# A change to a kernel

A Trainium2 kernel in Tile for eight cores. Each change is traced through the code before it is run; then its result is given, and at the end why.

## The inputs

From the reference program:

~~~python
kernel_name = 'mk_sandwich_d1_jaxref_r8_8caa69'
~~~

The reference program's inputs, by name, type and shape, before any split over the cores:

~~~text
L0_attn_x: bfloat16 [16, 256, 128]
L0_attn_fw_in_w: bfloat16 [512, 128]
L0_attn_fw_conv_w: bfloat16 [256, 1, 4]
L0_attn_fw_conv_b: bfloat16 [256]
L0_attn_fw_xproj_w: bfloat16 [40, 256]
L0_attn_fw_dt_w: bfloat16 [256, 8]
L0_attn_fw_dt_b: bfloat16 [256]
L0_attn_fw_Alog: bfloat16 [256, 16]
L0_attn_fw_Dp: bfloat16 [256]
L0_attn_fw_out_w: bfloat16 [128, 256]
L0_attn_bw_in_w: bfloat16 [512, 128]
L0_attn_bw_conv_w: bfloat16 [256, 1, 4]
L0_attn_bw_conv_b: bfloat16 [256]
L0_attn_bw_xproj_w: bfloat16 [40, 256]
L0_attn_bw_dt_w: bfloat16 [256, 8]
L0_attn_bw_dt_b: bfloat16 [256]
L0_attn_bw_Alog: bfloat16 [256, 16]
L0_attn_bw_Dp: bfloat16 [256]
L0_attn_bw_out_w: bfloat16 [128, 256]
L0_attn_proj_w: bfloat16 [128, 256]
L0_attn_proj_b: bfloat16 [128]
L0_attn_ln_w: bfloat16 [128]
L0_attn_ln_b: bfloat16 [128]
L0_ffn_w1_w: bfloat16 [512, 128]
L0_ffn_w1_s: bfloat16 [512]
L0_ffn_w2_w: bfloat16 [512, 128]
L0_ffn_w2_s: bfloat16 [512]
L0_ffn_h1_w: bfloat16 [512, 512]
L0_ffn_h1_s: bfloat16 [512]
L0_ffn_h2_w: bfloat16 [512, 512]
L0_ffn_h2_s: bfloat16 [512]
L0_ffn_w3_w: bfloat16 [128, 512]
L0_ffn_w3_s: bfloat16 [128]
~~~

## The kernel

This version passes the check below.

~~~python
import numpy as np
import concourse.bass as bass
from concourse import mybir
AF = mybir.ActivationFunctionType
ALU = mybir.AluOpType
BF = mybir.dt.bfloat16
F32 = mybir.dt.float32
EPS = 1e-5
def input_shard_spec():
    return {"L0_attn_x": (("core_a", "core_b", "hbm"), None, None)}
def kernel(tc, ins, outs):
    from contextlib import ExitStack
    with ExitStack() as es:
        es.enter_context(tc.manual_schedule(engines={mybir.EngineType.Activation, mybir.EngineType.DVE, mybir.EngineType.Pool, mybir.EngineType.PE}))
        body(tc, ins, outs, es)
def body(tc, ins, outs, es):
    nc = tc.nc
    out = outs[0]
    V, S, G, T = nc.vector, nc.scalar, nc.gpsimd, nc.tensor
    A = lambda k: ins["L0_attn_" + k]
    W = lambda k: ins["L0_ffn_" + k]
    DIRS = ("fw", "bw")
    cp = es.enter_context(tc.sbuf_pool(name="cst", bufs=1))
    wp = es.enter_context(tc.sbuf_pool(name="wrk", bufs=2))
    pp = es.enter_context(tc.psum_pool(name="ps", bufs=2))
    dp = es.enter_context(tc.tile_pool(name="dr", bufs=1, space=bass.MemoryType.DRAM))
    def ct(shape, dt, name):
        return cp.tile(shape, dt, name=name)
    x = ct([128, 2, 2, 128], BF, "x")
    ident = ct([128, 128], BF, "ident")
    inw, convw, cvec, alog, xpw, dtw, outw = {}, {}, {}, {}, {}, {}, {}
    for d in DIRS:
        inw[d] = ct([128, 4, 128], BF, "inw" + d)
        convw[d] = ct([128, 2, 4], BF, "convw" + d)
        cvec[d] = ct([128, 3, 2], BF, "cvec" + d)
        xpw[d] = ct([40, 256], BF, "xpw" + d)
        dtw[d] = ct([128, 2, 8], BF, "dtw" + d)
        alog[d] = ct([128, 2, 16], BF, "alog" + d)
        outw[d] = ct([128, 256], BF, "outw" + d)
    def ld(eng, dst, src):
        eng.dma_start(out=dst, in_=src)
    def load(d, what, eng=None):
        eng = eng or nc.sync
        if what == "convw":
            ld(eng, convw[d][:], A(d + "_conv_w")[:, :, :].rearrange("(h p) o k -> p h (o k)", p=128))
        elif what == "inw":
            ld(eng, inw[d][:, 0:2], A(d + "_in_w")[0:256, :].rearrange("(b p) i -> p b i", p=128))
        elif what == "inz":
            ld(eng, inw[d][:, 2:4], A(d + "_in_w")[256:512, :].rearrange("(b p) i -> p b i", p=128))
        elif what == "alog":
            ld(eng, alog[d][:], A(d + "_Alog")[:, :].rearrange("(h p) n -> p h n", p=128))
        elif what == "xpw":
            ld(eng, xpw[d][:], A(d + "_xproj_w")[:, :])
        elif what == "dtw":
            ld(eng, dtw[d][:], A(d + "_dt_w")[:, :].rearrange("(h p) r -> p h r", p=128))
        else:
            for j, nm in enumerate(("_conv_b", "_dt_b", "_Dp")):
                ld(eng, cvec[d][:, j, :], A(d + nm)[:].rearrange("(h p) -> p h", p=128))
    spm = tc.manual_schedule(engines={mybir.EngineType.SP})
    spm.__enter__()
    load("fw", "inw", nc.scalar)
    load("fw", "convw")
    ld(nc.sync, x[:, 0], A("x")[0, :, :].rearrange("(p t) d -> p t d", t=2))
    ld(nc.sync, x[:, 1], A("x")[1, :, :].rearrange("(t p) d -> p t d", t=2))
    load("fw", "alog")
    load("fw", "xpw")
    load("fw", "dtw")
    load("fw", "cvec")
    load("bw", "convw")
    load("bw", "inw")
    load("bw", "inz")
    load("fw", "inz")
    load("bw", "xpw")
    load("bw", "dtw")
    load("bw", "cvec")
    load("bw", "alog")
    one = ct([128, 1], F32, "one")
    junk = ct([128, 1], F32, "junk")
    wz = ct([128, 256], F32, "wz")
    mhalf = ct([128, 4], F32, "mhalf")
    ones1 = ct([1, 128], BF, "ones1")
    xT = ct([128, 2, 262], BF, "xT")
    Ebw = ct([128, 4, 128, 16], BF, "Ebw")
    Ed = dp.tile([4, 128, 2048], BF, name="Ed")
    Ed2 = dp.tile([4, 128, 1024], BF, name="Ed2")
    mask = ct([128, 128, 4], BF, "mask")
    NB = 8
    dAt = [ct([128, 2, 4, 256], F32, f"dA{i}") for i in range(4)]
    dA = [dAt[i // 2][:, i % 2] for i in range(NB)]
    V.memset(one[:], 1.0)
    V.memset(wz[:], 0.0)
    V.memset(mhalf[:], -0.5)
    V.memset(xT[:, :, 0:3], 0.0)
    V.memset(xT[:, :, 259:262], 0.0)
    V.memset(ones1[:], 1.0)
    V.memset(Ebw[:, 0], 0.0)
    wzb = wz[:].bitcast(BF)
    S.activation(junk[:], one[:], AF.Exp)
    G.memset(ident[:], 0.0)
    G.affine_select(out=ident[:], in_=ident[:], compare_op=ALU.not_equal, fill=1.0, base=0,
                    pattern=[[-1, 128]], channel_multiplier=1)
    G.tensor_copy(mask[:], ident[:].unsqueeze(2).broadcast_to([128, 128, 4]))
    for a in dA:
        G.memset(a[:, :, 0:1], 0.0)
    def warm(k, n=512, tag="y"):
        for _ in range(k):
            pj = pp.tile([128, 512], F32, name="pj", tag=tag)
            T.matmul(pj[:, :n], lhsT=wzb[:, :128], rhs=wzb[:, :n], start=True, stop=True)
    def rstd_of(mv, k, nm):
        ve = wp.tile([128, k], F32, name="ve", tag="ve")
        V.tensor_scalar_add(ve[:], mv[:, :, 1], EPS)
        rs = wp.tile([128, k], F32, name="rs", tag="rs" + nm)
        G.tensor_tensor(rs[:], ve[:], mhalf[:, :k], ALU.pow)
        return rs
    def stats(srcs, nm):
        k = len(srcs)
        mv = wp.tile([128, k, 2], F32, name="mv", tag="mv" + nm)
        for i, s_ in enumerate(srcs):
            st = wp.tile([128, 6], F32, name="st", tag="st", bufs=4)
            V.bn_stats(st[:], s_)
            V.bn_aggr(mv[:, i, :], st[:])
        return mv, rstd_of(mv, k, nm)
    def tok(s, t):
        return slice(t, 256, 2) if s == 0 else slice(t * 128, (t + 1) * 128)
    dtTs = {}
    cvf, negA, WK, WZ, xpT, WcT, dks = {}, {}, {}, {}, {}, {}, {}
    def prep_a(d):
        na = ct([128, 2, 16], F32, "na" + d)
        S.activation(na[:], alog[d][:], AF.Exp)
        negA[d] = ct([128, 2, 16], F32, "negA" + d)
        G.tensor_scalar(negA[d][:], na[:], -1.0, 0.0, ALU.mult, ALU.add)
    def prep_c(d):
        cvf[d] = ct([128, 3, 2], F32, "cvf" + d)
        G.tensor_copy(cvf[d][:], cvec[d][:])
    def prep_dk(d, h, eng):
        dk = wp.tile([128, 4, 128], BF, name="dk", tag="dk")
        eng.tensor_tensor(dk[:], ident[:].unsqueeze(1).broadcast_to([128, 4, 128]),
                          convw[d][:, h, :].unsqueeze(2).broadcast_to([128, 4, 128]), ALU.mult)
        dks[d, h] = dk
    def prep_w(d, h, evac, tag):
        if d not in WK:
            WK[d] = ct([128, 2, 4, 128], BF, "WK" + d)
        pw = pp.tile([128, 4, 128], F32, name="pw", tag=tag)
        T.matmul(pw[:], lhsT=inw[d][:, h, :], rhs=dks[d, h][:], start=True, stop=True)
        evac(WK[d][:, h], pw[:])
    def prep_x0(d, e1, e2, tag="m"):
        pz = pp.tile([128, 128 + 512], BF, name="pz", tag=tag)
        for h in range(2):
            T.transpose(pz[:8, 128 + h * 128:256 + h * 128], dtw[d][:, h, :], ident[:])
        for h in range(2):
            T.transpose(pz[:, h * 40:h * 40 + 40], xpw[d][:, h * 128:(h + 1) * 128], ident[:40, :40])
        dtT = ct([8, 256], BF, "dtT" + d)
        e1(dtT[:], pz[:8, 128:384])
        xpT[d] = ct([128, 2, 40], BF, "xpT" + d)
        e2(xpT[d][:], pz[:, 0:80].rearrange("p (h c) -> p h c", h=2))
        dtTs[d] = dtT
    def prep_x1(d, tag="m"):
        dtT = dtTs[d]
        pc = pp.tile([128, 2, 256], F32, name="pc", tag=tag)
        for h in range(2):
            T.matmul(pc[:, h, :], lhsT=xpw[d][0:8, h * 128:(h + 1) * 128], rhs=dtT[:], start=True, stop=True)
        WcT[d] = ct([128, 2, 256], BF, "WcT" + d)
        return pc
    def prep_z(d, evac, tag="m"):
        pz = pp.tile([128, 2, 128], BF, name="pzz", tag=tag)
        for h in range(2):
            T.transpose(pz[:, h, :], inw[d][:, 2 + h, :], ident[:])
        WZ[d] = ct([128, 2, 128], BF, "WZ" + d)
        evac(WZ[d][:], pz[:])
    u, zs, delta, Cb, duT = {}, {}, {}, {}, {}
    def conv(d, h, tag):
        pu = pp.tile([128, 2, 256], F32, name="pu", tag=tag)
        for k in range(4):
            o = k if d == "fw" else 6 - k
            T.matmul(pu[:], lhsT=WK[d][:, h, k, :], rhs=xT[:, :, o:o + 256], start=(k == 0), stop=(k == 3))
        return pu
    def usilu(d, h, pu):
        u[d, h] = ct([128, 2, 256], BF, f"u{d}{h}")
        S.activation(u[d, h][:], pu[:], AF.Silu, bias=cvf[d][:, 0, h:h + 1])
    def zproj(d, h, tag):
        pz = pp.tile([128, 2, 256], F32, name="pzp", tag=tag)
        T.matmul(pz[:], lhsT=WZ[d][:, h, :], rhs=xT[:, :, 3:259], start=True, stop=True)
        return pz
    def zsilu(d, h, pz):
        zs[d, h] = ct([128, 2, 256], BF, f"zs{d}{h}")
        S.activation(zs[d, h][:], pz[:], AF.Silu)
    def bproj(d, tag):
        pb = pp.tile([128, 4, 16], F32, name="pb", tag=tag)
        for i in range(4):
            s, t = divmod(i, 2)
            for h in range(2):
                T.matmul(pb[:, i, :], lhsT=u[d, h][:, s, t * 128:(t + 1) * 128], rhs=xpT[d][:, h, 8:24], start=(h == 0), stop=(h == 1))
        bt = ct([128, 4, 16], BF, "bt" + d)
        V.tensor_copy(bt[:], pb[:])
        return bt
    def cproj(d, evac):
        pc = pp.tile([128, 512], F32, name="pC", tag="m")
        for h in range(2):
            T.matmul(pc[:16, :], lhsT=xpT[d][:, h, 24:40], rhs=u[d, h][:], start=(h == 0), stop=(h == 1))
        cs = ct([16, 512], BF, "cs" + d)
        evac(cs[:], pc[:16, :])
        cd = dp.tile([16, 512], BF, name="cd" + d)
        nc.sync.dma_start(out=cd[:], in_=cs[:])
        Cb[d] = ct([128, 16, 512], BF, "Cb" + d)
        return cd
    def cload(d, cd, q):
        nc.sync.dma_start(out=Cb[d][:, q * 4:q * 4 + 4, :], in_=cd[q * 4:q * 4 + 4, :].unsqueeze(0).broadcast_to([128, 4, 512]))
    def ediag(bt):
        ed = Ed[:]
        nc.sync.dma_start(out=bass.AP(ed.tensor, ed.offset, [[2064, 128], [128 * 2048, 4], [1, 16]]), in_=bt[:])
    def dproj(d, h, tag):
        pd = pp.tile([128, 512], F32, name="pd", tag=tag)
        for h2 in range(2):
            T.matmul(pd[:], lhsT=WcT[d][:, h2, h * 128:(h + 1) * 128], rhs=u[d, h2][:], start=(h2 == 0), stop=(h2 == 1))
        return pd
    def dsoft(d, h, pd):
        delta[d, h] = ct([128, 2, 256], F32, f"delta{d}{h}")
        S.activation(delta[d, h][:].rearrange("p s l -> p (s l)"), pd[:], AF.Softplus, bias=cvf[d][:, 1, h:h + 1])
    def du_mul(d, h):
        du = wp.tile([128, 2, 256], BF, name="du", tag="du", bufs=2)
        V.tensor_mul(du[:], delta[d, h][:], u[d, h][:])
        return du
    def du_tr(d, h, du, evac, tag):
        pt = pp.tile([128, 4, 128], BF, name="pt", tag=tag)
        for i in range(4):
            s, t = divmod(i, 2)
            T.transpose(pt[:, i, :], du[:, s, t * 128:(t + 1) * 128], ident[:])
        duT[d, h] = ct([128, 4, 128], BF, f"duT{d}{h}")
        evac(duT[d, h][:], pt[:])
    DpD = {}
    def prep_dp(d):
        DpD[d] = ct([128, 2, 128], BF, "DpD" + d)
        for h in range(2):
            G.tensor_scalar(DpD[d][:, h, :], ident[:], cvf[d][:, 2, h:h + 1], 0.0, ALU.mult, ALU.add)
    def table(f):
        S.activation(junk[:], one[:], f)
    VC, SC = V.tensor_copy, S.copy
    warm(7)
    def ln1_n(s):
        mv, rs = ms[s]
        xns[s] = []
        for t in range(2):
            xn = wp.tile([128, 128], BF, name="xn", tag="xn", bufs=4)
            V.tensor_scalar(xn[:], x[:, s, t, :], mv[:, t, 0:1], rs[:, t:t + 1], ALU.subtract, ALU.mult)
            xns[s].append(xn)
    def ln1_t(s):
        pT = pp.tile([128, 2, 128], BF, name="pT", tag="m")
        for t in range(2):
            T.transpose(pT[:, t, :], xns[s][t][:], ident[:])
        xns[s] = pT
    def ln1_e(s):
        pT = xns[s]
        if s == 0:
            VC(xT[:, s, 3:259].rearrange("i (p t) -> i t p", t=2), pT[:])
        else:
            VC(xT[:, s, 3:259], pT[:].rearrange("i t p -> i (t p)"))
    def conv_s(d, s, h):
        for k in range(4):
            o = k if d == "fw" else 6 - k
            T.matmul(pus[h][:, s, :], lhsT=WK[d][:, h, k, :], rhs=xT[:, s, o:o + 256], start=(k == 0), stop=(k == 3),
                     skip_group_check=True)
    prep_dk("fw", 0, V)
    prep_dk("fw", 1, G)
    ms = [stats([x[:, s, t, :] for t in range(2)], "l1") for s in range(2)]
    prep_w("fw", 0, SC, "dbu")
    prep_w("fw", 1, SC, "dbu")
    prep_a("fw")
    table(AF.Silu)
    prep_c("fw")
    prep_x0("fw", VC, VC)
    pcw = prep_x1("fw")
    SC(WcT["fw"][:], pcw[:])
    xns = {}
    ln1_n(0)
    ln1_t(0)
    ln1_n(1)
    ln1_t(1)
    ln1_e(0)
    ln1_e(1)
    pus = [pp.tile([128, 2, 256], F32, name="pu", tag="dbu") for h in range(2)]
    for h in range(2):
        for sq in range(2):
            conv_s("fw", sq, h)
    for h in range(2):
        usilu("fw", h, pus[h])
    prep_dk("bw", 0, G)
    prep_dk("bw", 1, G)
    prep_c("bw")
    prep_dp("fw")
    prep_w("bw", 0, VC, "y")
    prep_w("bw", 1, VC, "y")
    table(AF.Softplus)
    pd = [dproj("fw", 0, "m")]
    bt = bproj("fw", "y")
    pd.append(dproj("fw", 1, "dbu"))
    for h in range(2):
        dsoft("fw", h, pd[h])
    Efw = wp.tile([128, 4096], BF, name="Efw", tag="ea", bufs=1)[:].rearrange("p (q i l n) -> p q i l n", q=2, i=4, n=4)
    Efw2 = wp.tile([128, 4096], BF, name="Efw2", tag="eb", bufs=1)[:].rearrange("p (i l n) -> p i l n", i=4, n=8)
    def efw(eng, q, a=0, b=4):
        eng.tensor_tensor(Efw[:, q, :, :, a:b], mask[:, :, a:b].unsqueeze(1).broadcast_to([128, 4, 128, b - a]),
                          bt[:, :, q * 4 + a:q * 4 + b].unsqueeze(2).broadcast_to([128, 4, 128, b - a]), ALU.mult)
    for i in range(4):
        nc.sync.dma_start(out=Ed2[i], in_=Ebw[:, 0, :64, :].rearrange("p l n -> p (l n)"))
    cdf = cproj("fw", VC)
    cload("fw", cdf, 0)
    ed2 = Ed2[:]
    nc.sync.dma_start(out=bass.AP(ed2.tensor, ed2.offset, [[1032, 128], [128 * 1024, 4], [1, 8]]), in_=bt[:, :, 8:16])
    cload("fw", cdf, 1)
    nc.sync.dma_start(out=Efw2.rearrange("p i l n -> p i (l n)"), in_=Ed2[:].rearrange("i p c -> p i c"))
    cload("fw", cdf, 2)
    cload("fw", cdf, 3)
    for i in range(4):
        nc.sync.dma_start(out=Ed[i], in_=Ebw[:, 0].rearrange("p l n -> p (l n)"))
    table(AF.Exp)
    efw(G, 1)
    ex = {}
    ex["u0"] = conv("bw", 0, "m")
    du0 = du_mul("fw", 0)
    efw(V, 0)
    du_tr("fw", 0, du0, VC, "y")
    prep_dp("bw")
    for d in DIRS:
        ld(nc.sync, outw[d][:], A(d + "_out_w")[:, :])
    projw = ct([128, 256], BF, "projw")
    ld(nc.sync, projw[:], A("proj_w")[:, :])
    projb = ct([1, 128], BF, "projb")
    ld(nc.sync, projb[:], A("proj_b")[:].unsqueeze(0))
    lnwb = ct([128, 2, 128], BF, "lnwb")
    ld(nc.sync, lnwb[:, 0, :], A("ln_w")[:].unsqueeze(0).broadcast_to([128, 128]))
    ld(nc.sync, lnwb[:, 1, :], A("ln_b")[:].unsqueeze(0).broadcast_to([128, 128]))
    w12 = ct([128, 2, 4, 128], BF, "w12")
    h12 = wp.tile([128, 2, 4, 512], BF, name="h12", tag="big", bufs=1)
    w3 = ct([128, 512], BF, "w3")
    sv = ct([128, 4, 4], BF, "sv")
    s3 = ct([128, 1], BF, "s3")
    for j, nm in enumerate(("w1", "w2")):
        ld(nc.sync, w12[:, j], W(nm + "_w")[:, :].rearrange("(b p) i -> p b i", p=128))
    for j, nm in enumerate(("h1", "h2")):
        ld(nc.sync, h12[:, j], W(nm + "_w")[:, :].rearrange("(b p) i -> p b i", p=128))
    ld(nc.sync, w3[:], W("w3_w")[:, :])
    for j, nm in enumerate(("w1", "w2", "h1", "h2")):
        ld(nc.sync, sv[:, j, :], W(nm + "_s")[:].rearrange("(b p) -> p b", p=128))
    ld(nc.sync, s3[:], W("w3_s")[:].unsqueeze(1))
    spm.__exit__(None, None, None)
    prT = ct([128, 2, 128], BF, "prT")
    prS = ct([128, 128], BF, "prS")
    Wo = {}
    svf = ct([128, 4, 4], F32, "svf")
    w12T = ct([128, 2, 4, 128], BF, "w12T")
    h12T = ct([128, 2, 4, 512], BF, "h12T")
    w3T = ct([128, 4, 128], BF, "w3T")
    def wt(p4, dst, nm):
        p = pp.tile([128, 4, 128], BF, name="p" + nm, tag="m")
        for b, src in enumerate(p4):
            T.transpose(p[:, b, :], src, ident[:])
        S.copy(dst, p[:, :len(p4), :])
    def prep_pr():
        wt([projw[:, i * 128:(i + 1) * 128] for i in range(2)], prT[:], "pr")
        G.tensor_add(prS[:], prT[:, 0, :], prT[:, 1, :])
    def prep_o(i):
        d = DIRS[i]
        pw = pp.tile([128, 2, 128], F32, name="pwo", tag="m")
        for h in range(2):
            T.matmul(pw[:, h, :], lhsT=outw[d][:, h * 128:(h + 1) * 128], rhs=prT[:, i, :], start=True, stop=True)
        Wo[d] = ct([128, 2, 128], BF, "Wo" + d)
        S.copy(Wo[d][:], pw[:])
    def prep_s():
        G.tensor_copy(svf[:], sv[:])
        G.tensor_scalar(svf[:, 0, :], svf[:, 0, :], 0.5, 0.0, ALU.mult, ALU.add)
        G.tensor_tensor(svf[:, 1, :], svf[:, 1, :], svf[:, 0, :], ALU.mult)
        s3f = ct([128, 1], F32, "s3f")
        G.tensor_copy(s3f[:], s3[:])
        G.tensor_scalar(w3[:], w3[:], s3f[:], 0.0, ALU.mult, ALU.add)
        for b in range(4):
            G.tensor_scalar(w12[:, 1, b, :], w12[:, 1, b, :], svf[:, 1, b:b + 1], 0.0, ALU.mult, ALU.add)
    def ffn_w(i):
        if i < 2:
            wt([w12[:, i, b, :] for b in range(4)], w12T[:, i], "w12")
        elif i < 10:
            j, kb = divmod(i - 2, 4)
            wt([h12[:, j, b, kb * 128:(kb + 1) * 128] for b in range(4)], h12T[:, j, kb, :].rearrange("p (b o) -> p b o", b=4), "h12")
        else:
            wt([w3[:, b * 128:(b + 1) * 128] for b in range(4)], w3T[:], "w3")
    yps, yg, pbs, hhs, gs = {}, {}, {}, {}, {}
    chunks = [("fw", 0, h, c) for h in range(2) for c in range(8)] + \
             [("bw", 0, h, c) for h in range(2) for c in range(4)] + \
             [("hf", t, h, c) for t in (1, 0) for h in range(2) for c in range(2)]
    LAST = len(chunks) - 1
    def exps(i):
        d, s, h, c = chunks[i]
        a = dA[i % NB]
        if d == "fw":
            av = a.rearrange("p (s n) l -> p s n l", s=2)
            for n in range(2):
                S.activation(av[:, :, n, 1:256], delta[d, h][:, :, 1:256], AF.Exp, scale=negA[d][:, h, c * 2 + n:c * 2 + n + 1])
        else:
            if chunks[i - NB][0] == "fw":
                G.memset(a[:, :, 255:256], 0.0)
            for n in range(4):
                S.activation(a[:, n, 0:255], delta[d, h][:, s, 0:255], AF.Exp, scale=negA[d][:, h, c * 4 + n:c * 4 + n + 1])
    def pair_view(k):
        return dAt[k][:].rearrange("p u n l -> p u (n l)").rearrange("p u (n l) -> p u n l", l=128)
    def exps_pair(k):
        h, c = divmod(k, 2)
        av = pair_view(k)
        for n in range(8):
            S.activation(av[:, :, n, :], delta["bw", h][:, 1, :].rearrange("p (u l) -> p u l", u=2), AF.Exp,
                         scale=negA["bw"][:, h, c * 8 + n:c * 8 + n + 1])
        G.memset(av[:, 1, :, 127:128], 0.0)
    carry = {}
    def carry_in(k):
        av = pair_view(k)
        cy = wp.tile([128, 8], BF, name="cy", tag="cy", bufs=2)
        G.tensor_tensor(cy[:], av[:, 0, :, 127], hhs[24 + k][:].rearrange("p (n l) -> p n l", l=128)[:, :, 0], ALU.mult)
        G.memset(av[:, 0, :, 127:128], 0.0)
        carry[k] = cy
    def da_of(i):
        if i < 24:
            return dA[i % NB].rearrange("p n l -> p (n l)")
        return dAt[(i - 24) % 4][:, 1 if i < 28 else 0].rearrange("p n l -> p (n l)")
    def dbu(i, fill=True):
        d, s, h, c = chunks[i]
        if d == "fw":
            pb = pp.tile([128, 2, 2, 256], F32, name="pbu", tag="dbu")
            n0 = c * 2
            for s in range(2):
                for t in range(2):
                    e = Efw[:, n0 // 4, s * 2 + t, :, n0 % 4:n0 % 4 + 2] if n0 < 8 else Efw2[:, s * 2 + t, :, n0 - 8:n0 - 6]
                    T.matmul(pb[:, s, :, t * 128:(t + 1) * 128], lhsT=duT[d, h][:, s * 2 + t, :],
                             rhs=e.rearrange("p l n -> p n l"), start=(t == 0), stop=(t == 1), skip_group_check=True)
            pbs[i] = pb[:].rearrange("p s n l -> p (s n l)")
        elif d == "hf":
            pb = pp.tile([128, 8, 128], F32, name="pbu", tag="dbu")
            for n2 in range(2):
                n = c * 8 + n2 * 4
                T.matmul(pb[:, n2 * 4:n2 * 4 + 4, :], lhsT=duT["bw", h][:, 2 + s, :],
                         rhs=Ebw[:, 2 + s, :, n:n + 4].rearrange("p l n -> p n l"), start=True, stop=(s == 1), skip_group_check=True)
                if s == 0:
                    T.matmul(pb[:, n2 * 4:n2 * 4 + 4, 127], lhsT=ident[:], rhs=carry[i - 28][:, n2 * 4:n2 * 4 + 4],
                             start=False, stop=True, skip_group_check=True)
            pbs[i] = pb[:].rearrange("p n l -> p (n l)")
        else:
            pb = pp.tile([128, 4, 256], F32, name="pbu", tag="dbu")
            for n2 in range(2):
                n = c * 4 + n2 * 2
                for t in range(2):
                    T.matmul(pb[:, n2 * 2:n2 * 2 + 2, t * 128:(t + 1) * 128], lhsT=duT[d, h][:, s * 2 + t, :],
                             rhs=Ebw[:, s * 2 + t, :, n:n + 2].rearrange("p l n -> p n l"), start=(t == 0), stop=(t == 1),
                             skip_group_check=True)
            pbs[i] = pb[:].rearrange("p n l -> p (n l)")
    def scan(i, a=0, b=1024):
        d = chunks[i][0]
        if i not in hhs:
            hhs[i] = wp.tile([128, 1024], BF, name="hh", tag="hh", bufs=4)
        hh = hhs[i][:, a:b]
        av, bv = da_of(i)[:, a:b], pbs[i][:, a:b]
        if d == "fw":
            V.tensor_tensor_scan(hh, av, bv, 0.0, ALU.mult, ALU.add)
        else:
            V.tensor_tensor_scan(hh[:, ::-1], av[:, ::-1], bv[:, ::-1], 0.0, ALU.mult, ALU.add)
    def cmul(i, eng=None, n0=0, n1=8):
        eng = eng or G
        d, s, h, c = chunks[i]
        if i not in gs:
            gs[i] = wp.tile([128, 1024], BF, name="g", tag="g", bufs=4)
        g = gs[i][:]
        if d == "fw":
            eng.tensor_tensor(g.rearrange("p (s n l) -> p s n l", s=2, n=2), hhs[i][:].rearrange("p (s n l) -> p s n l", s=2, n=2),
                              Cb[d][:, c * 2:c * 2 + 2, :].rearrange("p n (s l) -> p s n l", s=2), ALU.mult)
        elif d == "bw":
            eng.tensor_tensor(g.rearrange("p (n l) -> p n l", n=4), hhs[i][:].rearrange("p (n l) -> p n l", n=4),
                              Cb[d][:, c * 4:c * 4 + 4, 0:256], ALU.mult)
        else:
            eng.tensor_tensor(g.rearrange("p (n l) -> p n l", n=8)[:, n0:n1, :], hhs[i][:].rearrange("p (n l) -> p n l", n=8)[:, n0:n1, :],
                              Cb["bw"][:, c * 8 + n0:c * 8 + n1, 256 + s * 128:384 + s * 128], ALU.mult)
    def yacc(i, n0=0, n1=8):
        d, s, h, c = chunks[i]
        key = (d, s, h)
        if c == 0 and n0 == 0:
            yp = yps[key] = pp.tile([128, 512], F32, name="yp", tag="y")
            if d == "fw":
                T.matmul(yp[:], lhsT=DpD[d][:, h, :], rhs=u[d, h][:], start=True, stop=False)
            elif d == "bw":
                T.matmul(yp[:, :256], lhsT=DpD[d][:, h, :], rhs=u[d, h][:, s, :], start=True, stop=False)
            else:
                T.matmul(yp[:, :128], lhsT=DpD["bw"][:, h, :], rhs=u["bw", h][:, 1, s * 128:(s + 1) * 128], start=True, stop=False)
        yp = yps[key]
        g = gs[i][:]
        if d == "fw":
            gv = g.rearrange("p (s n l) -> p s n l", s=2, n=2)
            for n in range(2):
                T.matmul(yp[:], lhsT=ident[:], rhs=gv[:, :, n, :], start=False, stop=(c == 7 and n == 1))
        elif d == "bw":
            for n in range(4):
                T.matmul(yp[:, :256], lhsT=ident[:], rhs=g[:, n * 256:(n + 1) * 256], start=False, stop=(c == 3 and n == 3))
        else:
            for n in range(n0, n1):
                T.matmul(yp[:, :128], lhsT=ident[:], rhs=g[:, n * 128:(n + 1) * 128], start=False, stop=(c == 1 and n == 7))
    def ygate(i):
        d, s, h, c = chunks[i]
        if d == "fw" and c == 7:
            yg[d, h] = ct([128, 2, 256], BF, f"yg{d}{h}")
            V.tensor_mul(yg[d, h][:], yps[d, s, h][:].rearrange("p (s l) -> p s l", s=2), zs[d, h][:])
        elif d == "bw" and c == 3:
            yg[d, s, h] = ct([128, 256], BF, f"yg{d}{s}{h}")
            V.tensor_mul(yg[d, s, h][:], yps[d, s, h][:, :256], zs[d, h][:, s, :])
        elif d == "hf" and c == 1:
            if s == 1:
                yg["bw", 1, h] = ct([128, 256], BF, f"ygb1{h}")
            V.tensor_mul(yg["bw", 1, h][:, s * 128:(s + 1) * 128], yps[d, s, h][:, :128], zs["bw", h][:, 1, s * 128:(s + 1) * 128])
    class Post:
        def __init__(self, s, ts, nm, tag):
            self.s, self.ts, self.nm, self.tag = s, ts, nm, tag
            self.k = len(ts)
            self.N = 128 * self.k
        def ps(self, shape, dt, name, tag=None):
            return pp.tile(shape, dt, name=name, tag=tag or self.tag)
        def sb(self, shape, dt, name):
            return wp.tile(shape, dt, name=name, tag=name + self.nm, bufs=1)
        def stats(self, f, nm):
            self.mv, self.rs = stats([f(i) for i in range(self.k)], nm + self.nm)
        def po_a(self, tag=None):
            s = self.s
            self.po = po = self.ps([128, self.k, 128], F32, "po", tag)
            for i, t in enumerate(self.ts):
                T.matmul(po[:, i, :], lhsT=ones1[:], rhs=projb[:], start=(i == 0), stop=False, skip_group_check=True)
                T.matmul(po[:, i, :], lhsT=xT[:, s, 3:259][:, tok(s, t)], rhs=prS[:], start=False, stop=False, skip_group_check=True)
                for h in range(2):
                    T.matmul(po[:, i, :], lhsT=yg["fw", h][:, s, tok(s, t)], rhs=Wo["fw"][:, h, :], start=False, stop=False, skip_group_check=True)
                T.matmul(po[:, i, :], lhsT=yg["bw", s, 0][:, tok(s, t)], rhs=Wo["bw"][:, 0, :], start=False, stop=False, skip_group_check=True)
        def po_b(self):
            s, po = self.s, self.po
            for i, t in enumerate(self.ts):
                T.matmul(po[:, i, :], lhsT=yg["bw", s, 1][:, tok(s, t)], rhs=Wo["bw"][:, 1, :], start=False, stop=(i == self.k - 1), skip_group_check=True)
        def ln_a(self):
            po = self.po
            self.stats(lambda i: po[:, i, :], "p1")
            self.t0 = self.sb([128, self.k, 128], F32, "t0")
            for i in range(self.k):
                V.scalar_tensor_tensor(self.t0[:, i, :], po[:, i, :], self.mv[:, i, 0:1], lnwb[:, 0, :], ALU.subtract, ALU.mult)
        def ln_b(self):
            t1 = self.t1 = self.sb([128, self.k, 128], F32, "t1")
            for i in range(self.k):
                V.scalar_tensor_tensor(t1[:, i, :], self.t0[:, i, :], self.rs[:, i:i + 1], lnwb[:, 1, :], ALU.mult, ALU.add)
            self.stats(lambda i: t1[:, i, :], "p2")
            for i in range(self.k):
                V.tensor_scalar(t1[:, i, :], t1[:, i, :], self.mv[:, i, 0:1], 0.0, ALU.subtract, ALU.add)
        def ln_c(self):
            x2 = self.x2 = self.sb([128, self.k, 128], F32, "x2")
            for i, t in enumerate(self.ts):
                V.scalar_tensor_tensor(x2[:, i, :], self.t1[:, i, :], self.rs[:, i:i + 1], x[:, self.s, t, :], ALU.mult, ALU.add)
            self.stats(lambda i: x2[:, i, :], "p3")
        def ln_d(self, evac):
            pT = self.ps([128, self.N], BF, "pT2")
            for i in range(self.k):
                xn = wp.tile([128, 128], BF, name="xn2", tag="xn", bufs=4)
                V.tensor_scalar(xn[:], self.x2[:, i, :], self.mv[:, i, 0:1], self.rs[:, i:i + 1], ALU.subtract, ALU.mult)
                T.transpose(pT[:, i * 128:(i + 1) * 128], xn[:], ident[:])
            self.xT2 = self.sb([128, self.N], BF, "xn2T")
            evac(self.xT2[:], pT[:])
            if self.s == 0:
                hb = wp.tile([128, 4096], BF, name="hba", tag="ea", bufs=1)[:, :3072]
            else:
                if "hb" not in yg:
                    yg["hb"] = wp.tile([128, 4096], BF, name="hbb", tag="eb", bufs=1)
                hb = yg["hb"][:, self.ts[0] * 2048:self.ts[0] * 2048 + 1536]
            self.hT, self.g0, self.g1 = [hb[:, a * 4 * self.N:(a + 1) * 4 * self.N].rearrange("p (j n) -> p j n", j=4) for a in range(3)]
            self.gl = {}
        def glu_mm(self, j):
            pa = self.ps([128, 2, self.N], F32, "pa")
            for i in range(2):
                T.matmul(pa[:, i, :], lhsT=w12T[:, i, j, :], rhs=self.xT2[:], start=True, stop=True)
            th = wp.tile([128, self.N], F32, name="th", tag="th" + self.nm, bufs=2)
            S.activation(th[:], pa[:, 0, :], AF.Tanh, scale=svf[:, 0, j:j + 1])
            self.gl[j] = pa, th
        def glu_v(self, j):
            pa, th = self.gl[j]
            sa = wp.tile([128, self.N], F32, name="sa", tag="sa" + self.nm, bufs=2)
            V.scalar_tensor_tensor(sa[:], th[:], 1.0, pa[:, 0, :], ALU.add, ALU.mult)
            V.tensor_mul(self.hT[:, j, :], pa[:, 1, :], sa[:])
        def hid(self, l, js):
            cur, nx = (self.hT, self.g0) if l == 0 else (self.g0, self.g1)
            for j in js:
                pg = self.ps([128, self.N], F32, "pg")
                for k in range(4):
                    T.matmul(pg[:], lhsT=h12T[:, l, k, j * 128:(j + 1) * 128], rhs=cur[:, k, :], start=(k == 0), stop=(k == 3))
                S.activation(nx[:, j, :], pg[:], AF.Gelu, scale=svf[:, 2 + l, j:j + 1])
        def fin_a(self):
            self.po = po = self.ps([128, self.k, 128], F32, "po3")
            for i in range(self.k):
                for k in range(4):
                    T.matmul(po[:, i, :], lhsT=self.g1[:, k, i * 128:(i + 1) * 128], rhs=w3T[:, k, :], start=(k == 0), stop=(k == 3))
            self.stats(lambda i: po[:, i, :], "p4")
            self.y = self.sb([128, self.k, 128], F32, "t0")
            for i in range(self.k):
                V.tensor_scalar(self.y[:, i, :], po[:, i, :], self.mv[:, i, 0:1], 0.0, ALU.subtract, ALU.add)
        def fin_b(self):
            self.ob = self.sb([128, self.N], BF, "ob")
            for i in range(self.k):
                V.scalar_tensor_tensor(self.ob[:, i * 128:(i + 1) * 128], self.y[:, i, :], self.rs[:, i:i + 1], self.x2[:, i, :], ALU.mult, ALU.add)
        def gather(self):
            s = self.s
            if "ev" not in yg:
                yg["ev"] = wp.tile([128, 4 * 8 * 128], BF, name="ev", tag="big", bufs=1)
            o = 0 if s == 0 else 2048 + self.ts[0] * 1024
            ev = yg["ev"][:, o:o + 8 * self.N].rearrange("p (r f) -> p r f", r=8)
            with tc.collective(replica_groups=[list(range(8))], shared_outs=[ev], sems=1) as cc:
                (recv,) = cc.sems
                inc = cc.remote_dma_broadcast_einops(ev, self.ob[:], remote_sem=recv, repeat="R p f -> S p R f")
                cc.wait_inc(recv, inc, acquire=[ev])
            if s == 0:
                nc.sync.dma_start(out=out[:, :, :].rearrange("(r s) (p t) d -> s p r (t d)", s=2, t=2)[0], in_=ev)
            else:
                nc.sync.dma_start(out=out[:, :, :].rearrange("(r s) (t p) d -> s t p r d", s=2, t=2)[1, self.ts[0]], in_=ev)
    P0, PU, PL = Post(0, (0, 1), "a", "m"), Post(1, (1,), "b", "m"), Post(1, (0,), "c", "dbu")
    def slot(i):
        if i == 0:
            ex["du"] = du_mul("fw", 1)
            du_tr("fw", 1, ex["du"], SC, "y")
            pcw = prep_x1("bw", "y")
            SC(WcT["bw"][:], pcw[:])
            prep_a("bw")
        elif i == 4:
            ex["z0"] = zproj("fw", 0, "y")
            table(AF.Silu)
            usilu("bw", 0, ex["u0"])
            usilu("bw", 1, ex["u1"])
            zsilu("fw", 0, ex["z0"])
        elif i == 5:
            zsilu("fw", 1, zproj("fw", 1, "m"))
            zsilu("bw", 0, zproj("bw", 0, "m"))
            zsilu("bw", 1, zproj("bw", 1, "y"))
            table(AF.Softplus)
        elif i == 7:
            for h in range(2):
                dsoft("bw", h, dproj("bw", h, "m"))
            table(AF.Exp)
        elif i == 8:
            btb = bproj("bw", "m")
            ediag(btb)
            nc.sync.dma_start(out=Ebw[:].rearrange("p i l n -> p i (l n)"), in_=Ed[:].rearrange("i p c -> p i c"))
        elif i == 9:
            cdb = cproj("bw", SC)
            for q in range(4):
                cload("bw", cdb, q)
        elif i in (10, 11):
            du_tr("bw", i - 10, du_mul("bw", i - 10), SC, "m")
            if i == 11:
                prep_s()
        elif i == 12:
            prep_pr()
        elif i in (13, 14):
            prep_o(i - 13)
        elif 15 <= i <= 24:
            ffn_w(i - 15)
        if i == 25:
            ffn_w(10)
            P0.po_a()
            P0.po_b()
            P0.ln_a()
        elif i == 26:
            P0.ln_b()
        elif i == 27:
            P0.ln_c()
            table(AF.Gelu)
        elif i == 28:
            P0.ln_d(SC)
            P0.glu_mm(0)
            P0.glu_mm(1)
        elif i == 29:
            P0.glu_v(0)
            P0.glu_v(1)
            P0.glu_mm(2)
            P0.glu_mm(3)
        elif i == 30:
            P0.glu_v(2)
            P0.glu_v(3)
            PU.po_a()
            PU.po_b()
            PU.ln_a()
            P0.hid(0, [0, 1])
        elif i == 31:
            PU.ln_b()
            P0.hid(0, [2, 3])
    ne = ny = 0
    upto = {0: 5, 1: 7, 2: 9, 3: 10, 4: 10, 5: 10, 6: 10, 7: 10}
    ne = 0
    for _ in range(3):
        exps(ne)
        ne += 1
    dbu(0)
    ex["u1"] = conv("bw", 1, "m")
    prep_z("fw", SC, "y")
    prep_z("bw", SC, "y")
    prep_x0("bw", SC, SC, "y")
    for i in range(LAST + 1):
        if i < LAST:
            dbu(i + 1)
        if i < LAST:
            scan(i)
        else:
            scan(i, 512, 1024)
            scan(i, 0, 512)
        while ne < min(upto.get(i, i + 5), 24):
            exps(ne)
            ne += 1
        if i in (17, 19, 21, 23):
            exps_pair((i - 17) // 2)
        if 25 <= i <= 28:
            carry_in(i - 25)
        if i < LAST:
            cmul(i)
        lag = 3 if i < 23 else 2
        while ny <= i - lag:
            yacc(ny)
            ygate(ny)
            ny += 1
        slot(i)
    cmul(LAST, G, 4, 8)
    cmul(LAST, V, 0, 4)
    PL.po_a("y")
    yacc(LAST - 1)
    yacc(LAST, 0, 8)
    PU.ln_c()
    ygate(LAST)
    PL.po_b()
    PL.ln_a()
    PU.ln_d(SC)
    PL.ln_b()
    for j in range(4):
        PU.glu_mm(j)
        PU.glu_v(j)
    PL.ln_c()
    P0.hid(1, [0, 1, 2, 3])
    PL.ln_d(VC)
    for j in range(4):
        PL.glu_mm(j)
        PL.glu_v(j)
    PU.hid(0, [0, 1, 2, 3])
    P0.fin_a()
    PL.hid(0, [0, 1, 2, 3])
    P0.fin_b()
    P0.gather()
    PU.hid(1, [0, 1, 2, 3])
    PL.hid(1, [0, 1, 2, 3])
    PU.fin_a()
    PU.fin_b()
    PU.gather()
    PL.fin_a()
    PL.fin_b()
    PL.gather()
~~~

## The check

Each version is built for the chip and then run in the instruction-level simulator with its race detector on. The run must end, and the outputs must be finite and agree with the reference within bounds. A version can fail by a data race, a semaphore race, a deadlock, NaN or inf, wrong values, a read of memory that it has not written, or a refusal by the build. The simulator fills memory that was never written with NaN and refuses most reads of bytes that still belong to an earlier tile. Tile gives a tile its slot at its first write; tiles of one tag take their slots in the order in which the code first writes them, while other ready work may be reordered; a deadlock over slots is found when the kernel is built. The race detector takes semaphore waits and drains, with what follows from them, as order. Queue order serves between TensorE's matmuls and transposes, except in the row-tile case below; on another engine it does not order a compute instruction's write after an earlier compute instruction's read, whatever the distance. It also counts as data races, when nothing orders them, two engines on one PSUM bank and 32-partition quadrant, reads included; two matmuls from different row tiles of one tiling mode into one bank and quadrant; and two Pool instructions in which different Q7 cores both read or both write the same 16 partitions, the cores being counted from each operand's start partition. A wait on an engine's compute instruction covers its earlier compute instructions. Most reads of SBUF or PSUM bytes last written under another tensor's name are refused, padding included.

## Change 1, to the kernel above

~~~diff
--- before.py
+++ after.py
@@ -395,8 +395,6 @@
             for n in range(2):
                 S.activation(av[:, :, n, 1:256], delta[d, h][:, :, 1:256], AF.Exp, scale=negA[d][:, h, c * 2 + n:c * 2 + n + 1])
         else:
-            if chunks[i - NB][0] == "fw":
-                G.memset(a[:, :, 255:256], 0.0)
             for n in range(4):
                 S.activation(a[:, n, 0:255], delta[d, h][:, s, 0:255], AF.Exp, scale=negA[d][:, h, c * 4 + n:c * 4 + n + 1])
     def pair_view(k):
@@ -407,7 +405,13 @@
         for n in range(8):
             S.activation(av[:, :, n, :], delta["bw", h][:, 1, :].rearrange("p (u l) -> p u l", u=2), AF.Exp,
                          scale=negA["bw"][:, h, c * 8 + n:c * 8 + n + 1])
-        G.memset(av[:, 1, :, 127:128], 0.0)
+    def resets(i):
+        if i >= 28 or chunks[i][0] == "fw":
+            return
+        if chunks[i][0] == "bw":
+            G.memset(dA[i % NB][:, :, 255:256], 0.0)
+        else:
+            G.memset(pair_view(i - 24)[:, 1, :, 127:128], 0.0)
     carry = {}
     def carry_in(k):
         av = pair_view(k)
@@ -496,7 +500,7 @@
                 T.matmul(yp[:, :256], lhsT=ident[:], rhs=g[:, n * 256:(n + 1) * 256], start=False, stop=(c == 3 and n == 3))
         else:
             for n in range(n0, n1):
-                T.matmul(yp[:, :128], lhsT=ident[:], rhs=g[:, n * 128:(n + 1) * 128], start=False, stop=(c == 1 and n == 7))
+                T.matmul(yp[:, :128], lhsT=ident[:], rhs=g[:, n * 128:(n + 1) * 128], start=False, stop=(c == 1 and n == (3 if n1 == 4 else 7) and not (n0 == 4)))
     def ygate(i):
         d, s, h, c = chunks[i]
         if d == "fw" and c == 7:
@@ -568,7 +572,12 @@
             self.hT, self.g0, self.g1 = [hb[:, a * 4 * self.N:(a + 1) * 4 * self.N].rearrange("p (j n) -> p j n", j=4) for a in range(3)]
             self.gl = {}
         def glu_mm(self, j):
-            pa = self.ps([128, 2, self.N], F32, "pa")
+            if self.N == 128:
+                if j == 0:
+                    self.pa4 = self.ps([128, 4, 2, 128], F32, "pa4", "dbu")
+                pa = self.pa4[:, j]
+            else:
+                pa = self.ps([128, 2, self.N], F32, "pa")
             for i in range(2):
                 T.matmul(pa[:, i, :], lhsT=w12T[:, i, j, :], rhs=self.xT2[:], start=True, stop=True)
             th = wp.tile([128, self.N], F32, name="th", tag="th" + self.nm, bufs=2)
@@ -613,7 +622,7 @@
                 nc.sync.dma_start(out=out[:, :, :].rearrange("(r s) (p t) d -> s p r (t d)", s=2, t=2)[0], in_=ev)
             else:
                 nc.sync.dma_start(out=out[:, :, :].rearrange("(r s) (t p) d -> s t p r d", s=2, t=2)[1, self.ts[0]], in_=ev)
-    P0, PU, PL = Post(0, (0, 1), "a", "m"), Post(1, (1,), "b", "m"), Post(1, (0,), "c", "dbu")
+    P0, PU, PL = Post(0, (0, 1), "a", "m"), Post(1, (1,), "b", "m"), Post(1, (0,), "c", "y")
     def slot(i):
         if i == 0:
             ex["du"] = du_mul("fw", 1)
@@ -652,10 +661,10 @@
             prep_pr()
         elif i in (13, 14):
             prep_o(i - 13)
-        elif 15 <= i <= 24:
-            ffn_w(i - 15)
+        if 23 <= i <= 27:
+            for k in range((i - 23) * 2, min((i - 22) * 2, 11) if i < 27 else 11):
+                ffn_w(k)
         if i == 25:
-            ffn_w(10)
             P0.po_a()
             P0.po_b()
             P0.ln_a()
@@ -671,19 +680,18 @@
         elif i == 29:
             P0.glu_v(0)
             P0.glu_v(1)
+            PU.po_a()
+            PU.po_b()
+            PU.ln_a()
             P0.glu_mm(2)
             P0.glu_mm(3)
         elif i == 30:
             P0.glu_v(2)
             P0.glu_v(3)
-            PU.po_a()
-            PU.po_b()
-            PU.ln_a()
-            P0.hid(0, [0, 1])
+            PU.ln_b()
+            P0.hid(0, [0, 1, 2, 3])
         elif i == 31:
-            PU.ln_b()
-            P0.hid(0, [2, 3])
-    ne = ny = 0
+            PU.ln_c()
     upto = {0: 5, 1: 7, 2: 9, 3: 10, 4: 10, 5: 10, 6: 10, 7: 10}
     ne = 0
     for _ in range(3):
@@ -694,14 +702,22 @@
     prep_z("fw", SC, "y")
     prep_z("bw", SC, "y")
     prep_x0("bw", SC, SC, "y")
+    ny = 0
     for i in range(LAST + 1):
         if i < LAST:
             dbu(i + 1)
+        todo = []
+        while ny <= i - (3 if i < 22 else 2):
+            yacc(ny)
+            todo.append(ny)
+            ny += 1
         if i < LAST:
             scan(i)
         else:
             scan(i, 512, 1024)
+            cmul(i, G, 4, 8)
             scan(i, 0, 512)
+            cmul(i, V, 0, 4)
         while ne < min(upto.get(i, i + 5), 24):
             exps(ne)
             ne += 1
@@ -711,42 +727,45 @@
             carry_in(i - 25)
         if i < LAST:
             cmul(i)
-        lag = 3 if i < 23 else 2
-        while ny <= i - lag:
-            yacc(ny)
-            ygate(ny)
-            ny += 1
+        if i >= 14 and i + 2 < 28:
+            resets(i + 2)
+        for k in todo:
+            ygate(k)
         slot(i)
-    cmul(LAST, G, 4, 8)
-    cmul(LAST, V, 0, 4)
-    PL.po_a("y")
+    PL.po_a("m")
     yacc(LAST - 1)
-    yacc(LAST, 0, 8)
-    PU.ln_c()
+    yacc(LAST, 4, 8)
+    yacc(LAST, 0, 4)
     ygate(LAST)
     PL.po_b()
     PL.ln_a()
+    P0.hid(1, [0, 1])
     PU.ln_d(SC)
     PL.ln_b()
     for j in range(4):
         PU.glu_mm(j)
-        PU.glu_v(j)
+    PU.glu_v(0)
+    PU.glu_v(1)
+    P0.hid(1, [2, 3])
     PL.ln_c()
-    P0.hid(1, [0, 1, 2, 3])
+    PU.glu_v(2)
+    PU.glu_v(3)
     PL.ln_d(VC)
+    PU.hid(0, [0, 1])
     for j in range(4):
         PL.glu_mm(j)
+    P0.fin_a()
+    for j in range(4):
         PL.glu_v(j)
-    PU.hid(0, [0, 1, 2, 3])
-    P0.fin_a()
-    PL.hid(0, [0, 1, 2, 3])
     P0.fin_b()
     P0.gather()
+    PU.hid(0, [2, 3])
+    PL.hid(0, [0, 1, 2, 3])
     PU.hid(1, [0, 1, 2, 3])
-    PL.hid(1, [0, 1, 2, 3])
     PU.fin_a()
     PU.fin_b()
     PU.gather()
+    PL.hid(1, [0, 1, 2, 3])
     PL.fin_a()
     PL.fin_b()
     PL.gather()
~~~

### Trace

1. Hunks in order.
- `exps`: the memset of column 255 leaves the bw branch.
- `exps_pair`: the memset of column 127 leaves; a new `resets(i)` does both.
- `yacc`: new stop condition for hf chunks.
- `glu_mm`: for N = 128, one tile `pa4` [128,4,2,128] F32 in tag "dbu" replaces four `pa` tiles.
- PL's tag goes from "dbu" to "y".
- `ffn_w(0..10)` moves to slots 23..27; PU's phases move a slot earlier.
- Loop: `yacc` precedes `scan`, `ygate` follows `cmul`, the lag changes at 22, `resets(i+2)` is called, and the last `cmul` is split among the scans.
- Tail: reordered, with PU's and PL's `glu_mm` run four at a time before `glu_v`.

2. Are all decay resets still written before their scans? The call covers i+2 = 16..27. Chunk 16: `exps(16)` is issued at trip 12 and writes `a[:, n, 0:255]`; the reset of column 255 comes at trip 14, the scan at trip 16. Chunk 23: exps at 18 (upto 23 there, so at trip 19 at the latest), reset at 21, scan at 23, and `exps_pair(3)` after that scan. The previous fw users of `dA[i % 8]`, chunks 8..15, were scanned at least six trips before the reset. Column 255 is covered.

3. For the hf chunks: `exps_pair(k)` runs at trips 17, 19, 21, 23. Resets of 24..27 come at trips 22..25, after their pairs (23 precedes 25 for k = 3). Scans follow at 24..27. Chunks 28..31 rely on `G.memset(av[:, 0, :, 127:128], 0.0)` in `carry_in` at 25..28. No reset is missing or overwritten.

4. Stop flag: `yacc(LAST, 4, 8)` has n0 = 4 and never stops; `yacc(LAST, 0, 4)` stops at n = 3, issued last. The default call stops at n = 7 with c = 1. One stop per group.

5. Does moving `yacc` before `ygate` exhaust tag "y"? At trip 22 todo is [19, 20]: chunk 20 opens a second yp while chunk 19's is ungated. Two slots hold both, since fw h=1 (chunks 8..15) was gated at trip 18. At trips 25/26 the next opening (24) comes after the gate of 19. Tag g has four slots: `cmul(i)` reuses the slot of i-4, whose `yacc` was issued by trip i-1.

6. Split last chunk: scan of 512:1024 writes n = 4..7, which `cmul(i, G, 4, 8)` reads; scan 0:512 feeds `cmul(i, V, 0, 4)`. Both halves of g are written before the two `yacc(LAST, ...)`.

7. Moved reads: `PU.po_b` at slot 29 needs `yg["bw",1,1]` columns 128:256, gated from chunk 27, whose `yacc` is at trip 29 and `ygate` precedes `slot`. `P0.po_a` at 25 needs chunk 23, gated at 25. `ffn_w` finishes at 27, before `P0.glu_mm(0)` at 28. Each has its writer ahead.

8. PSUM space: `pa4` is 4*2*128*4 = 4096 bytes, equal to the `pbu` tiles of tag "dbu". Two of those make 4 banks, with 2 for "m" and 2 for "y": 8. It fits. Inside `pa4`, j takes 1024 bytes, so j = 0, 1 share the first bank and j = 2, 3 the second.

9. Can four `glu_mm` run before any `glu_v`? The `th` tiles carry `tag="th" + self.nm, bufs=2`. Tanh 2 therefore needs the slot of th0, released only by `glu_v(0)`, its reader. For PU: the DVE items before `PU.glu_v(0)` are `PL.ln_b`, independent of the later tanhs. `glu_v(0)` reads the first bank and needs only matmuls 0, 1 and tanhs 0, 1. It runs, tanh 2 gets its slot, matmul 3 follows tanh 2, and tanh 3 gets the slot of th1 after `glu_v(1)`. No cycle here, provided the queues advance independently.

10. PL differs. The order is:
`PL.glu_mm(0..3)`, `P0.fin_a()`, then `PL.glu_v(0..3)`.
DVE, ScalarE and PE are all in the manual schedule, so each keeps its written order. On DVE, `PL.glu_v(0)` stands behind the `bn_stats` and subtracts of `P0.fin_a`. Those read `po3`, written by PE matmuls standing behind the matmuls of `PL.glu_mm(3)`.

11. Does `PL.glu_mm(3)` wait for anything? It writes `pa4[:, 3]` at bytes 3072..4095, in the bank whose bytes 2048..3071 tanh 2 reads on ScalarE. The Trainium skill's PSUM page says two engines on one bank and quadrant at once collide, disjoint columns included, and Tile serializes such same-bank pairs within a tensor. So matmul 3 waits for the earlier-written tanh 2.

12. Closing the chain: tanh 2 waits for th0's slot; th0 is released by `PL.glu_v(0)`; that waits behind `P0.fin_a`'s DVE work; that waits for the `fin_a` matmuls; those stand behind matmul 3; matmul 3 waits for tanh 2. This is a cycle. Could another th slot help? bufs=2, th0 and th1 are both unread, as `PL.glu_v(1)` is later still. Nor does DVE reordering help, since it is under `manual_schedule`.

13. Other tail places: `PL.po_a("m")` is released by `PL.ln_a` before `P0.hid(1, [0, 1])` needs both slots; PL's `pT2` in "y" follows `ygate(LAST)`. The removed `ne = ny = 0` is replaced by `ny = 0` and `ne = 0`.

14. Weighing: resets, stops and moved reads hold. The fault is the loop of PL's tanh 2, `glu_v(0)`, `fin_a` and matmul 3. It follows from fixed queue orders and two slots, so it stands on every schedule, and is expected as a slot deadlock when the kernel is built. Were the same-bank wait absent, matmul 3 against tanh 2 could be a bank conflict instead; that is the lesser possibility.

Verdict before the run: it deadlocks (chance of passing: 8 in 100).

### Result

The version deadlocked.

~~~text
concourse.bass_interp.DeadlockException: Deadlock detected!
Tile th_1388 (needed by I-1389, InstActivation from kernel.py::584) is waiting for a slot of tag 'thb' of pool 'wrk' (bufs=2); all of that tag's slots are held by th_1380, th_1384.
If the tiles on a line above must be live at the same time, raise bufs= for their tag or give some of them another tag.
Core 0, ins I-1390, InstMatmult from kernel.py::582 deadlocked waiting for instruction I-1389, InstActivation from kernel.py::584 to complete in instruction I-1390
Core 0, ins I-1391, InstMatmult from kernel.py::582 deadlocked waiting for instruction I-1389, InstActivation from kernel.py::584 to complete in instruction I-1391
Core 0, ins I-1391, InstMatmult from kernel.py::582 deadlocked waiting for instruction I-1390, InstMatmult from kernel.py::582 to start in instruction I-1391
Core 0, ins I-1393, InstActivation from kernel.py::584 deadlocked waiting for instruction I-1391, InstMatmult from kernel.py::582 to complete in instruction I-1393
Core 0, ins I-1393, InstActivation from kernel.py::584 deadlocked waiting for instruction I-1390, InstMatmult from kernel.py::582 to complete in instruction I-1393
Core 0, ins I-1393, InstActivation from kernel.py::584 deadlocked waiting for instruction I-1389, InstActivation from kernel.py::584 to start in instruction I-1393
Core 0, ins I-1395, InstTensorScalarPtr from kernel.py::589 deadlocked waiting for instruction I-1391, InstMatmult from kernel.py::582 to complete in instruction I-1395
Core 0, ins I-1395, InstTensorScalarPtr from kernel.py::589 deadlocked waiting for instruction I-1389, InstActivation from kernel.py::584 to complete in instruction I-1395
Core 0, ins I-1395, InstTensorScalarPtr from kernel.py::589 deadlocked waiting for instruction I-1393, InstActivation from kernel.py::584 to complete in instruction I-1395
Core 0, ins I-1396, InstTensorTensor from kernel.py::590 de
~~~

## Trying a fix

The message names tag 'thb', PU's, which step 9 cleared; step 12 put the cycle in PL. I-1389 is PU's tanh 2; th_1380 and th_1384, the unread th0 and th1, fill bufs=2. I-1390 and I-1391 are the matmuls of j = 3, I-1393 is tanh 3. I-1395 is `glu_v(0)`'s first instruction; it waits for I-1391, I-1389 and I-1393, although it reads only the first bank, so the shared `pa4` tile likely orders it behind all four `glu_mm`. The rest is cut. Writing four `glu_mm` ahead of `glu_v` on one tile set this off, for PL also. A repair must supply four th slots. PU's readers all precede PL's first tanh, so one four-slot tag serves both in the bytes of the two two-slot tags.

~~~diff
--- before.py
+++ after.py
@@ -581,5 +581,5 @@
             for i in range(2):
                 T.matmul(pa[:, i, :], lhsT=w12T[:, i, j, :], rhs=self.xT2[:], start=True, stop=True)
-            th = wp.tile([128, self.N], F32, name="th", tag="th" + self.nm, bufs=2)
+            th = wp.tile([128, self.N], F32, name="th", tag="th" if self.N == 128 else "th" + self.nm, bufs=4 if self.N == 128 else 2)
             S.activation(th[:], pa[:, 0, :], AF.Tanh, scale=svf[:, 0, j:j + 1])
             self.gl[j] = pa, th
~~~

All four tanhs of PU get slots without any `glu_v`, so the wait of `glu_v(0)` for tanh 3 ends. PL's tanhs reuse slots whose readers, PU's four `glu_v`, stand earlier on DVE, and no longer wait behind `P0.fin_a`. The total stays 4 × 512 bytes per partition, so SBUF is unchanged. The risk is a second fault in the reordered tail or in the moved resets, hidden by the deadlock; the printed orders show none. Chance of passing: 84 in 100.

The patched version passed the check.

The run confirms that four `th` slots end the deadlock and that nothing else in the tail or the resets fails the check; the patched version was not run on a chip. The patch cures the fault for the check and keeps the hoisted `glu_mm` calls. It gives up separate tags: PL's tanhs now wait for PU's `glu_v` reads. Why `glu_v(0)` waits across banks stays likely only, and PL's need for the slots was not tested alone. "A repair must supply four th slots" is too strict: it holds only while all four `glu_mm` stand ahead of the first `glu_v` and `glu_v(0)` waits for all four. For the order before the change, with `glu_v(j)` directly after `glu_mm(j)`, two are enough.

## Why change 1 failed

The deciding rule comes from the message: a read of j = 0, in the first bank of `pa4`, is held for accesses to j = 2 and 3 in the second. So `PU.glu_v(0)` waits for tanh 2, while tanh 2 waits for a `th` slot that only PU's `glu_v` calls can free. Why the order spans two banks is not printed. In the kernel before the change each j had its own `pa`, and in the loops of PU and PL `glu_v(j)` directly followed `glu_mm(j)`, so two `th` slots were enough.

On a chip. The build stops while the instructions are being ordered, so no program exists and nothing reaches a chip.

The trace in hindsight. The forecast of a deadlock was right, but the place was wrong: the tag is PU's, and the cycle needs no `P0.fin_a`. Step 9's conclusion for PU is false, though its count of the `th` slots is true. "`glu_v(0)` reads the first bank and needs only matmuls 0, 1 and tanhs 0, 1" is contradicted by the message, and so is "No cycle here". Step 14's "The fault is the loop of PL's tanh 2" names the wrong Post. Step 2's "exps at 18" is corrected there: 23 comes at trip 19. Step 7 names `P0.po_a` as the reader of chunk 23's gate; `po_a` reads `yg["bw", s, 0]`, from chunk 19, and it is `P0.po_b`, called next in the same slot, that reads `yg["bw", s, 1]`, so the order still holds. Step 11's same-bank wait is borne out in PU, where both matmuls of j = 3 wait for tanh 2. Its byte range is too wide: tanh 2 reads `pa[:, 0, :]`, bytes 2048..2559 and not 2048..3071, which leaves the bank the same. No run tested the PL loop of steps 10 to 12 alone; the patched version still has that order of calls, but four slots of the shared tag `th`, whose PU readers stand earlier on DVE, remove its link.

To carry over. When several per-step PSUM tiles are merged into one and producers are hoisted ahead of consumers, count the companion tiles alive at once against `bufs`, and allow that a consumer of one part may wait for accesses to the whole merged tile, beyond its own bank.
